# A change to a kernel

A Trainium2 kernel in raw Bass. Each change is traced through the code before it is run; then its result is given, and at the end why.

## The inputs

From the reference program:

~~~python
kernel_name = 'mk_gnn_preln_d2_gnn_r64_66c376'
~~~

The reference program's inputs, by name, type and shape:

~~~text
x: float32 [100000, 48]
src: int32 [25000]
dst: int32 [25000]
edge_attr_32: float32 [25000, 32]
edge_weight: float32 [25000]
L0_gnn_w: float32 [48, 48]
L0_gnn_b: float32 [48]
L1_gnn_W1: float32 [128, 128]
L1_gnn_b1: float32 [128]
L1_gnn_W2: float32 [128, 48]
L1_gnn_b2: float32 [48]
~~~

## The kernel

This version passes the check below.

~~~python
import concourse.bass as bass
from concourse import mybir
from contextlib import ExitStack
N, D, E = 100000, 48, 25000
DE, HID = 32, 128
P = 128
GT = 4
GE = GT * P
NG = -(-E // GE)
SLOTS = 3
AHEAD1, AHEAD2 = 33, 33
ROWS = -(-N // P)
NPAD = ROWS * P
SPARE = GE
TABLE = NPAD + SPARE
CHUNK = 23
NC = ROWS // CHUNK
OUTS = 2 * SLOTS
EPS = 1e-5
def gnn_kernel(nc, x, ids, dst_rows, ew, ea, w, b, w1, b1, w2, b2, out):
    f32, i32 = mybir.dt.float32, mybir.dt.int32
    ALU, ACT, AX = mybir.AluOpType, mybir.ActivationFunctionType, mybir.AxisListType
    assert ROWS % CHUNK == 0 and NC == AHEAD1 + 1 == AHEAD2 + 1
    table = nc.dram_tensor("table", (TABLE, 2 * D), f32, kind="Internal").ap()
    table_parts = table.rearrange("n (k d) -> (n k) d", k=2)
    x_v = x.rearrange("(p r) d -> p (r d)", p=P)
    table_v = table[0:NPAD, :].rearrange("(p r) d -> p (r d)", p=P)
    table_spare = table[NPAD:TABLE, :].rearrange("(p r) d -> p (r d)", p=P)
    out_v = out[0:NPAD, :].rearrange("(p r) d -> p (r d)", p=P)
    out_spare = out[NPAD:TABLE, :].rearrange("(p r) d -> p (r d)", p=P)
    with ExitStack() as ctx:
        def sb(name, shape, dt=f32):
            return ctx.enter_context(nc.sbuf_tensor(name, shape, dt))
        def sem(name):
            return ctx.enter_context(nc.semaphore(name))
        def slot_sems(name):
            return [sem(f"{name}{s}") for s in range(SLOTS)]
        ident = sb("ident", [P, P])
        earlier = sb("earlier", [P, GE])
        spare_i = sb("spare_i", [P, GT], i32)
        spare = sb("spare", [P, GT])
        w_sb = sb("w_sb", [D + 1, D + 1])
        w1_sb = sb("w1_sb", [P, HID])
        w2_sb = sb("w2_sb", [HID, D])
        b1_sb = sb("b1_sb", [1, HID])
        ones = sb("ones", [1, P])
        b_sb = sb("b_sb", [P, D])
        b2_sb = sb("b2_sb", [P, D])
        eps = sb("eps", [P, 1])
        sum_row_all = sb("sum_row_all", [P, NG * GT], i32)
        row_all = sb("row_all", [P, NG * GT], i32)
        tot_all = sb("tot_all", [P, NG * GT * D])
        count_all = sb("count_all", [P, NG * GT])
        idx = sb("idx", [P, SLOTS, 2 * GT], i32)
        weight = sb("weight", [P, SLOTS, GT])
        dst_row = sb("dst_row", [P, SLOTS, GE], i32)
        dst_col = sb("dst_col", [P, SLOTS, GT])
        raw1 = sb("raw1", [P, SLOTS, GT, D])
        raw2 = sb("raw2", [P, SLOTS, GT, 2, 2 * D])
        x1 = sb("x1", [P, SLOTS, 2 * GT, D])
        cat = sb("cat", [P, SLOTS, GT, 2 * D + DE])
        same = sb("same", [P, SLOTS, GT, GE])
        wh = sb("wh", [P, SLOTS, GT, D + 1])
        xc = sb("xc", [P, SLOTS, 2 * GT, D])
        sq = sb("sq", [P, SLOTS, 2 * GT, D])
        var = sb("var", [P, SLOTS, 2 * GT])
        std = sb("std", [P, SLOTS, 2 * GT])
        sumT = sb("sumT", [P, SLOTS, GE])
        row = sb("row", [P, OUTS, GT], i32)
        tot = sb("tot", [P, OUTS, GT * D])
        scratch = sb("scratch", [P, GT, GE], mybir.dt.bfloat16)
        n_before = sb("n_before", [P, GT])
        offset = sb("offset", [P, GT])
        lead = sb("lead", [P, GT])
        row_f = sb("row_f", [P, GT])
        total = sb("total", [P, 2 * GT])
        rstd = sb("rstd", [P, 2 * GT])
        scale = sb("scale", [P, GT])
        bias2 = sb("bias2", [P, SLOTS, GT, D])
        catT = sb("catT", [P, GE])
        hid = sb("hid", [P, GT, HID])
        node_rows = sb("node_rows", [P, SLOTS, CHUNK, 2, D])
        x_rows = sb("x_rows", [P, SLOTS, CHUNK, D])
        zero = sb("zero", [P, SPARE // P * 2 * D])
        def bank(name):
            return ctx.enter_context(nc.psum_tensor(name, [P, GE], f32))
        ps_sum = [bank(f"ps_sum{s}") for s in range(SLOTS)]
        ps_out = [bank(f"ps_out{s}") for s in range(SLOTS)]
        ps_catT = bank("ps_catT")
        ps_hid = bank("ps_hid")
        masks, masks_ready, spare_ready = sem("masks"), sem("masks_ready"), sem("spare_ready")
        consts_loaded, w_loaded, bias_loaded = sem("consts_loaded"), sem("w_loaded"), sem("bias_loaded")
        consts_set, bias_filled = sem("consts_set"), sem("bias_filled")
        zero_ready, spare_stored = sem("zero_ready"), sem("spare_stored")
        vector_step = sem("vector_step")
        pool_turns = sem("pool_turns")
        class Layer:
            def __init__(self, n):
                self.loaded = slot_sems(f"loaded{n}_")
                self.gathered = slot_sems(f"gathered{n}_")
                self.added = sem(f"added{n}")
                self.centred = sem(f"centred{n}")
                self.squared = sem(f"squared{n}")
                self.var_ready = sem(f"var_ready{n}")
                self.std_ready = sem(f"std_ready{n}")
                self.row_ready = sem(f"row_ready{n}")
                self.h_ready = sem(f"h_ready{n}")
                self.summed = sem(f"summed{n}")
                self.sumT_ready = sem(f"sumT_ready{n}")
                self.product = sem(f"product{n}")
                self.tot_ready = sem(f"tot_ready{n}")
                self.staged = sem(f"staged{n}")
        one, two = Layer(1), Layer(2)
        transposed, catT_ready = sem("transposed"), sem("catT_ready")
        hidden, hid_ready = sem("hidden"), sem("hid_ready")
        x_loaded, table_stored = slot_sems("x_loaded"), slot_sems("table_stored")
        x_placed = sem("x_placed")
        rows_loaded, out_stored = slot_sems("rows_loaded"), slot_sems("out_stored")
        out_ready = sem("out_ready")
        def wait(eng, s, value):
            if not isinstance(value, int) or value > 0:
                eng.wait_ge(s, value)
        def steps(eng, start, end, body, turn=SLOTS):
            first = min(end, (start // turn + 1) * turn)
            turns = max(0, end - first) // turn
            for k in range(start, first):
                body(k, k % turn, k // turn)
            if turns:
                with eng.Fori(first // turn, first // turn + turns) as i:
                    for s in range(turn):
                        body(i * turn + s, s, i)
            for k in range(first + turns * turn, end):
                body(k, k % turn, k // turn)
        def begun(g, back=1):
            return not isinstance(g, int) or g >= back
        block = ctx.enter_context(nc.Block())
        @block.sync
        def _(sp):
            sp.dma_start(b_sb[:, :], b.partition_broadcast(P)).then_inc(bias_loaded, 16)
            def load_x(c, s, n):
                wait(sp, x_placed, c - SLOTS + 1)
                sp.dma_start(x_rows[:, s, :, :].rearrange("p r d -> p (r d)"), x_v[:, bass.ts(c, CHUNK * D)])\
                    .then_inc(x_loaded[s], 16)
            def load1(g, s, n):
                wait(sp, one.h_ready, g - SLOTS + 1)
                sp.dma_start(idx[:, s, :], ids[:, bass.ts(g, 2 * GT)]).then_inc(one.loaded[s], 16)
                sp.dma_start(dst_row[:, s, :], dst_rows[bass.ts(g, GE)].partition_broadcast(P)).then_inc(one.loaded[s], 16)
                sp.dma_start(weight[:, s, :], ew[:, bass.ts(g, GT)]).then_inc(one.loaded[s], 16)
            def load_both(g, s, n):
                load_x(g, s, n)
                load1(g, s, n)
            steps(sp, 0, SLOTS, load_both)
            sp.dma_start(b2_sb[:, :], b2.partition_broadcast(P)).then_inc(consts_loaded, 16)
            sp.dma_start(w1_sb[:, :], w1).then_inc(consts_loaded, 16)
            sp.dma_start(w2_sb[:, :], w2).then_inc(consts_loaded, 16)
            sp.dma_start(b1_sb[:, :], b1.rearrange("(a n) -> a n", a=1)).then_inc(consts_loaded, 16)
            sp.wait_ge(masks_ready, 1)
            sp.dma_start(w_sb[0:D, 0:D], w).then_inc(w_loaded, 16)
            steps(sp, SLOTS, AHEAD1, load_both)
            load_x(NC - 1, (NC - 1) % SLOTS, (NC - 1) // SLOTS)
            steps(sp, AHEAD1, NG, load1)
            def load2(g, s, n):
                wait(sp, two.h_ready, g - SLOTS + 1)
                wait(sp, transposed, g - SLOTS + 1)
                sp.dma_start(idx[:, s, :], ids[:, bass.ts(g, 2 * GT)]).then_inc(two.loaded[s], 16)
                sp.dma_start(dst_row[:, s, :], dst_rows[bass.ts(g, GE)].partition_broadcast(P)).then_inc(two.loaded[s], 16)
                sp.dma_start(cat[:, s, :, 2 * D:], ea[:, bass.ts(g, GT), :]).then_inc(two.loaded[s], 16)
            def load_rows(c, s, n):
                wait(sp, out_ready, c - SLOTS + 1)
                sp.dma_start(node_rows[:, s, :, :, :].rearrange("p r k d -> p (r k d)"),
                             table_v[:, bass.ts(c, CHUNK * 2 * D)]).then_inc(rows_loaded[s], 16)
            def load2_rows(g, s, n):
                load2(g, s, n)
                load_rows(g, s, n)
            sp.wait_ge(one.added, 16 * GT * NG)
            steps(sp, 0, AHEAD2, load2_rows)
            load_rows(NC - 1, (NC - 1) % SLOTS, (NC - 1) // SLOTS)
            steps(sp, AHEAD2, NG, load2)
            sp.wait_ge(two.added, 16 * GT * NG)
            for s in range(SLOTS):
                sp.wait_ge(out_stored[s], 16 * len(range(s, NC, SLOTS)))
            sp.wait_ge(spare_stored, 32)
        @block.gpsimd
        def _(pool):
            nc.gpsimd.memset(ident[:, :], 0.0).then_inc(masks, 1)
            nc.gpsimd.memset(earlier[:, :], 1.0).then_inc(masks, 1)
            pool.wait_ge(masks, 2)
            nc.gpsimd.affine_select(out=ident[:, :], in_=ident[:, :], compare_op=ALU.not_equal, fill=1.0,
                                    base=0, pattern=[[-1, P]], channel_multiplier=1).then_inc(masks, 1)
            nc.gpsimd.affine_select(out=earlier[:, :], in_=earlier[:, :], compare_op=ALU.is_gt, fill=0.0,
                                    base=GE - P, pattern=[[-1, GE]], channel_multiplier=1).then_inc(masks, 1)
            pool.wait_ge(masks, 4)
            nc.gpsimd.tensor_copy(w_sb[:, :], ident[0:D + 1, 0:D + 1]).then_inc(masks_ready, 1)
            nc.gpsimd.iota(spare_i[:, :], pattern=[[P, GT]], base=NPAD, channel_multiplier=1).then_inc(spare_ready, 1)
            def gather(source, to, s, column, done):
                pool.indirect_dma_start(to, None, source, bass.IndirectOffsetOnAxis(ap=idx[:, s, column:column + 1], axis=0),
                                        bounds_check=NPAD - 1, oob_is_err=False).then_inc(done, 16)
            def gather1(g, s, n, tiles):
                pool.wait_ge(one.loaded[s], 48 * (n + 1))
                pool.sem_inc(pool_turns, 1)
                for t in tiles:
                    gather(x, raw1[:, s, t, :], s, t, one.gathered[s])
            def gather2(g, s, n, tiles):
                pool.wait_ge(two.loaded[s], 48 * (n + 1))
                pool.sem_inc(pool_turns, 1)
                for t in tiles:
                    gather(table, raw2[:, s, t, 0, :], s, GT + t, two.gathered[s])
                    gather(table, raw2[:, s, t, 1, :], s, t, two.gathered[s])
            def add(to, layer, g, o):
                pool.wait_ge(layer.staged, g + 1)
                wait(pool, layer.added, g * (16 * GT))
                pool.sem_inc(pool_turns, 1)
                for t in range(GT):
                    pool.indirect_dma_start(to, bass.IndirectOffsetOnAxis(ap=row[:, o, t:t + 1], axis=0),
                                            tot[:, o, t * D:(t + 1) * D], None, compute_op=ALU.add).then_inc(layer.added, 16)
            def run_layer(to, layer, gather_group, ahead, start_ready):
                steps(pool, 0, ahead, lambda g, s, n: gather_group(g, s, n, range(GT)))
                start_ready()
                def gather_and_add(k, s, n):
                    for half in range(2):
                        gather_group(k, s, n, range(half * GT // 2, (half + 1) * GT // 2))
                        add(to, layer, k * 2 + (half - 2 * ahead), 2 * s + half)
                steps(pool, ahead, NG, gather_and_add)
                steps(pool, 2 * (NG - ahead), NG, lambda g, o, n: add(to, layer, g, o), turn=OUTS)
            def table_ready():
                for s in range(SLOTS):
                    pool.wait_ge(table_stored[s], 16 * len(range(s, NC, SLOTS)))
                pool.wait_ge(spare_stored, 32)
            def out_started():
                for s in range(SLOTS):
                    pool.wait_ge(out_stored[s], 16 * len(range(s, NC, SLOTS)))
            run_layer(table_parts, one, gather1, AHEAD1, table_ready)
            pool.wait_ge(one.added, 16 * GT * NG)
            run_layer(out, two, gather2, AHEAD2, out_started)
        @block.vector
        def _(dve):
            nc.vector.memset(ones[:, :], 1.0).then_inc(consts_set, 1)
            nc.vector.memset(eps[:, :], EPS).then_inc(consts_set, 1)
            nc.vector.memset(wh[:, :, :, D:D + 1], 1.0).then_inc(consts_set, 1)
            nc.vector.memset(zero[:, :], 0.0).then_inc(zero_ready, 1)
            dve.wait_ge(bias_loaded, 16)
            for s in range(SLOTS):
                nc.vector.tensor_copy(node_rows[:, s, :, 1, :], b_sb[:, :].unsqueeze(1).broadcast_to([P, CHUNK, D]))\
                    .then_inc(bias_filled, 1)
            dve.wait_ge(spare_ready, 1)
            nc.vector.tensor_copy(spare[:, :], spare_i[:, :]).then_inc(consts_set, 1)
            dve.wait_ge(consts_set, 4)
            dve.wait_ge(masks, 4)
            def over_features(a):
                return a.unsqueeze(2).broadcast_to([P, a.shape[1], D])
            def chain(base):
                count = [0]
                def link(instruction):
                    instruction.then_inc(vector_step, 1)
                    count[0] += 1
                    dve.wait_ge(vector_step, base + count[0])
                return link, count
            def compare(s):
                for t in range(GT):
                    last = nc.vector.tensor_scalar(same[:, s, t, :], dst_row[:, s, :], dst_col[:, s, t:t + 1], None, ALU.is_equal)
                return last
            def centre(layer, s, rows, link):
                count = rows.shape[1]
                link(nc.vector.tensor_reduce(total[:, 0:count], rows, AX.X, ALU.add))
                nc.vector.scalar_tensor_tensor(out=xc[:, s, 0:count, :], in0=over_features(total[:, 0:count]), scalar=-1.0 / D,
                                               in1=rows, op0=ALU.mult, op1=ALU.add).then_inc(layer.centred, 1)
            LINKS1 = 8
            def group1(g, s, n):
                link, links = chain(g * LINKS1)
                dve.wait_ge(one.loaded[s], 48 * (n + 1))
                link(nc.vector.tensor_copy(dst_col[:, s, :], idx[:, s, GT:2 * GT]))
                dve.wait_ge(one.gathered[s], 16 * GT * (n + 1))
                centre(one, s, raw1[:, s, :, :], link)
                wait(dve, one.summed, g - SLOTS + 1)
                compare(s)
                for t in range(GT):
                    last = nc.vector.scalar_tensor_tensor(
                        out=scratch[:, t, 0:(t + 1) * P], in0=dst_row[:, s, 0:(t + 1) * P], scalar=dst_col[:, s, t:t + 1],
                        in1=earlier[:, GE - (t + 1) * P:GE], op0=ALU.is_equal, op1=ALU.mult, accum_out=n_before[:, t:t + 1])
                dve.wait_ge(one.squared, g + 1)
                nc.vector.tensor_reduce(var[:, s, 0:GT], sq[:, s, 0:GT, :], AX.X, ALU.add).then_inc(one.var_ready, 1)
                link(last)
                link(nc.vector.tensor_tensor(offset[:, :], dst_col[:, s, :], spare[:, :], ALU.subtract))
                link(nc.vector.scalar_tensor_tensor(out=lead[:, :], in0=n_before[:, :], scalar=0.0, in1=offset[:, :],
                                                    op0=ALU.is_equal, op1=ALU.mult))
                link(nc.vector.tensor_tensor(row_f[:, :], lead[:, :], spare[:, :], ALU.add))
                nc.vector.tensor_copy(row_all[:, bass.ts(g, GT)], row_f[:, :])
                nc.vector.tensor_scalar(sum_row_all[:, bass.ts(g, GT)], row_f[:, :], 2.0, 1.0, ALU.mult, ALU.add)\
                    .then_inc(one.row_ready, 1)
                dve.wait_ge(one.std_ready, g + 1)
                link(nc.vector.reciprocal(rstd[:, 0:GT], std[:, s, 0:GT]))
                link(nc.vector.tensor_tensor(scale[:, :], rstd[:, 0:GT], weight[:, s, :], ALU.mult))
                nc.vector.scalar_tensor_tensor(out=wh[:, s, :, 0:D], in0=xc[:, s, 0:GT, :], scalar=0.0,
                                               in1=over_features(scale[:, :]), op0=ALU.max, op1=ALU.mult).then_inc(one.h_ready, 1)
                assert links[0] == LINKS1, links
            steps(dve, 0, NG, group1)
            dve.wait_ge(consts_loaded, 64)
            def total2(g, s, link):
                link(nc.vector.tensor_tensor(bias2[:, s, :, :], b2_sb[:, :].unsqueeze(1).broadcast_to([P, GT, D]),
                                             over_features(count_all[:, bass.ts(g, GT)]), ALU.mult))
                dve.wait_ge(two.product, g + 1)
                nc.vector.tensor_tensor(tot_all[:, bass.ts(g, GT * D)], ps_out[s][:, 0:GT * D],
                                        bias2[:, s, :, :].rearrange("p t d -> p (t d)"), ALU.add).then_inc(two.tot_ready, 1)
            LINKS2 = 5
            def group2(g, s, n):
                link, links = chain(g * LINKS2 + NG * LINKS1)
                dve.wait_ge(two.loaded[s], 48 * (n + 1))
                link(nc.vector.tensor_copy(dst_col[:, s, :], idx[:, s, GT:2 * GT]))
                dve.wait_ge(two.gathered[s], 32 * GT * (n + 1))
                parts = raw2[:, s, :, :, :].rearrange("p t k d -> p (t k) d")
                link(nc.vector.scalar_tensor_tensor(out=x1[:, s, :, :], in0=parts[:, :, D:2 * D], scalar=0.0,
                                                    in1=parts[:, :, 0:D], op0=ALU.max, op1=ALU.add))
                centre(two, s, x1[:, s, :, :], link)
                wait(dve, two.summed, g - SLOTS + 1)
                compare(s)
                dve.wait_ge(two.squared, g + 1)
                nc.vector.tensor_reduce(var[:, s, :], sq[:, s, :, :], AX.X, ALU.add).then_inc(two.var_ready, 1)
                if begun(g, 2):
                    total2(g - 2, (s - 2) % SLOTS, link)
                else:
                    link(nc.vector.memset(scratch[:, 0, 0:1], 0.0))
                dve.wait_ge(two.std_ready, g + 1)
                link(nc.vector.reciprocal(rstd[:, :], std[:, s, :]))
                for k in range(2):
                    scales = rstd[:, :].rearrange("p (t k) -> p k t", k=2)[:, k, :]
                    last = nc.vector.scalar_tensor_tensor(
                        out=cat[:, s, :, k * D:(k + 1) * D], in0=xc[:, s, :, :].rearrange("p (t k) d -> p k t d", k=2)[:, k, :, :],
                        scalar=0.0, in1=over_features(scales), op0=ALU.max, op1=ALU.mult)
                last.then_inc(two.h_ready, 1)
                assert links[0] == LINKS2, links
            def start_out(c, s, n):
                dve.wait_ge(rows_loaded[s], (n + 1) * 16)
                wait(dve, out_stored[s], n * 16)
                nc.vector.scalar_tensor_tensor(out=x_rows[:, s, :, :], in0=node_rows[:, s, :, 1, :], scalar=0.0,
                                               in1=node_rows[:, s, :, 0, :], op0=ALU.max, op1=ALU.add).then_inc(out_ready, 1)
            def group2_rows(g, s, n):
                group2(g, s, n)
                start_out(g, s, n)
            steps(dve, 0, AHEAD2, group2_rows)
            start_out(NC - 1, (NC - 1) % SLOTS, (NC - 1) // SLOTS)
            steps(dve, AHEAD2, NG, group2)
            link, _ = chain(NG * (LINKS1 + LINKS2))
            for g in (NG - 2, NG - 1):
                total2(g, g % SLOTS, link)
        @block.scalar
        def _(act):
            act.wait_ge(zero_ready, 1)
            act.dma_start(out_spare, zero[:, 0:SPARE // P * D]).then_inc(spare_stored, 16)
            act.dma_start(table_spare, zero[:, :]).then_inc(spare_stored, 16)
            act.wait_ge(consts_set, 4)
            def square(layer, g, s, count):
                act.wait_ge(layer.centred, g + 1)
                nc.scalar.activation(sq[:, s, 0:count, :], xc[:, s, 0:count, :], ACT.Square).then_inc(layer.squared, 1)
            def root(layer, g, s, count):
                act.wait_ge(layer.var_ready, g + 1)
                nc.scalar.activation(std[:, s, 0:count], var[:, s, 0:count], ACT.Sqrt, scale=1.0 / D, bias=eps[:, :])\
                    .then_inc(layer.std_ready, 1)
            def sums(layer, g, s, height):
                act.wait_ge(layer.summed, g + 1)
                wait(act, layer.product, g - SLOTS + 1)
                nc.scalar.activation(sumT[0:height, s, :], ps_sum[s][0:height, :], ACT.Copy).then_inc(layer.sumT_ready, 1)
            def total1(g, s):
                act.wait_ge(one.product, g + 1)
                product = ps_out[s][:, 0:GT * (D + 1)].rearrange("p (t d) -> p t d", t=GT)
                nc.scalar.activation(count_all[:, bass.ts(g, GT)], product[:, :, D], ACT.Copy)
                nc.scalar.activation(tot_all[:, bass.ts(g, GT * D)].rearrange("p (t d) -> p t d", t=GT), product[:, :, 0:D],
                                     ACT.Copy).then_inc(one.tot_ready, 1)
            def stage(layer, rows, g, o):
                act.wait_ge(layer.tot_ready, g + 1)
                act.wait_ge(one.row_ready, g + 1)
                wait(act, layer.added, (g - OUTS + 1) * (16 * GT))
                nc.scalar.activation(row[:, o, :], rows[:, bass.ts(g, GT)], ACT.Copy)
                nc.scalar.activation(tot[:, o, :], tot_all[:, bass.ts(g, GT * D)], ACT.Copy).then_inc(layer.staged, 1)
            def stage_two(layer, rows, k, s, ahead):
                for half in range(2):
                    stage(layer, rows, k * 2 + (half + 4 - 2 * ahead), 2 * ((s + 2) % SLOTS) + half)
            def stage_rest(layer, rows, ahead):
                steps(act, 2 * (NG - ahead), NG, lambda g, o, n: stage(layer, rows, g, o), turn=OUTS)
            def place_x(c, s, n):
                act.wait_ge(x_loaded[s], (n + 1) * 16)
                wait(act, table_stored[s], n * 16)
                nc.scalar.activation(node_rows[:, s, :, 0, :], x_rows[:, s, :, :], ACT.Copy).then_inc(x_placed, 1)
                act.wait_ge(x_placed, c + 1)
                act.dma_start(table_v[:, bass.ts(c, CHUNK * 2 * D)], node_rows[:, s, :, :, :].rearrange("p r k d -> p (r k d)"))\
                    .then_inc(table_stored[s], 16)
            def group1(g, s, n):
                square(one, g, s, GT)
                root(one, g, s, GT)
                if begun(g):
                    sums(one, g - 1, (s - 1) % SLOTS, D + 1)
                if begun(g, 2):
                    total1(g - 2, (s - 2) % SLOTS)
            def group1_x(g, s, n):
                group1(g, s, n)
                place_x(g, s, n)
            def group1_x_stage(g, s, n):
                group1_x(g, s, n)
                stage_two(one, sum_row_all, g, s, AHEAD1)
            def group1_stage(g, s, n):
                group1(g, s, n)
                stage_two(one, sum_row_all, g, s, AHEAD1)
            act.wait_ge(bias_filled, SLOTS)
            steps(act, 0, AHEAD1 - 2, group1_x)
            steps(act, AHEAD1 - 2, AHEAD1, group1_x_stage)
            place_x(NC - 1, (NC - 1) % SLOTS, (NC - 1) // SLOTS)
            steps(act, AHEAD1, NG - 2, group1_stage)
            steps(act, NG - 2, NG, group1)
            total1(NG - 2, (NG - 2) % SLOTS)
            sums(one, NG - 1, (NG - 1) % SLOTS, D + 1)
            total1(NG - 1, (NG - 1) % SLOTS)
            stage_rest(one, sum_row_all, AHEAD1)
            def group2(g, s, n):
                square(two, g, s, 2 * GT)
                root(two, g, s, 2 * GT)
                act.wait_ge(transposed, g + 1)
                nc.scalar.activation(catT[:, :], ps_catT[:, :], ACT.Copy).then_inc(catT_ready, 1)
                if begun(g):
                    sums(two, g - 1, (s - 1) % SLOTS, P)
                act.wait_ge(hidden, g + 1)
                nc.scalar.activation(hid[:, :, :].rearrange("p t d -> p (t d)"), ps_hid[:, :], ACT.Relu).then_inc(hid_ready, 1)
            def store_out(c, s, n):
                act.wait_ge(out_ready, c + 1)
                act.dma_start(out_v[:, bass.ts(c, CHUNK * D)], x_rows[:, s, :, :].rearrange("p r d -> p (r d)"))\
                    .then_inc(out_stored[s], 16)
            def group2_rows(g, s, n):
                group2(g, s, n)
                store_out(g, s, n)
            def group2_rows_stage(g, s, n):
                group2_rows(g, s, n)
                stage_two(two, row_all, g, s, AHEAD2)
            def group2_stage(g, s, n):
                group2(g, s, n)
                stage_two(two, row_all, g, s, AHEAD2)
            steps(act, 0, AHEAD2 - 2, group2_rows)
            steps(act, AHEAD2 - 2, AHEAD2, group2_rows_stage)
            store_out(NC - 1, (NC - 1) % SLOTS, (NC - 1) // SLOTS)
            steps(act, AHEAD2, NG - 2, group2_stage)
            steps(act, NG - 2, NG, group2)
            sums(two, NG - 1, (NG - 1) % SLOTS, P)
            stage_rest(two, row_all, AHEAD2)
        @block.tensor
        def _(pe):
            pe.wait_ge(masks, 4)
            pe.wait_ge(consts_set, 4)
            pe.wait_ge(consts_loaded, 64)
            pe.wait_ge(w_loaded, 16)
            def tile(t, width=P):
                return slice(t * width, (t + 1) * width)
            def node_sums(layer, g, s, left, height):
                for t in range(GT):
                    last = nc.tensor.matmul(ps_sum[s][0:height, :], left[:, t, :], same[:, s, t, :],
                                            start=t == 0, stop=t == GT - 1)
                last.then_inc(layer.summed, 1)
            def product(layer, g, s, right, height, width):
                pe.wait_ge(layer.sumT_ready, g + 1)
                wait(pe, layer.tot_ready, g - SLOTS + 1)
                for t in range(GT):
                    last = nc.tensor.matmul(ps_out[s][:, tile(t, width)], sumT[0:height, s, tile(t)], right,
                                            start=True, stop=True)
                last.then_inc(layer.product, 1)
            def group1(g, s, n):
                pe.wait_ge(one.h_ready, g + 1)
                node_sums(one, g, s, wh[:, s, :, :], D + 1)
                if begun(g):
                    product(one, g - 1, (s - 1) % SLOTS, w_sb[:, :], D + 1, D + 1)
            steps(pe, 0, NG, group1)
            product(one, NG - 1, (NG - 1) % SLOTS, w_sb[:, :], D + 1, D + 1)
            def group2(g, s, n):
                pe.wait_ge(two.h_ready, g + 1)
                for t in range(GT):
                    last = nc.tensor.transpose(ps_catT[:, tile(t)], cat[:, s, t, :], ident[:, :])
                last.then_inc(transposed, 1)
                pe.wait_ge(catT_ready, g + 1)
                for t in range(GT):
                    nc.tensor.matmul(ps_hid[:, tile(t)], catT[:, tile(t)], w1_sb[:, :], start=True, stop=False)
                    last = nc.tensor.matmul(ps_hid[:, tile(t)], ones[:, :], b1_sb[:, :], start=False, stop=True)
                last.then_inc(hidden, 1)
                if begun(g):
                    product(two, g - 1, (s - 1) % SLOTS, w2_sb[:, :], HID, D)
                pe.wait_ge(hid_ready, g + 1)
                node_sums(two, g, s, hid, P)
            steps(pe, 0, NG, group2)
            product(two, NG - 1, (NG - 1) % SLOTS, w2_sb[:, :], HID, D)
def kernel(x, src, dst, edge_attr_32, edge_weight, L0_gnn_w, L0_gnn_b, L1_gnn_W1, L1_gnn_b1, L1_gnn_W2, L1_gnn_b2):
    import numpy as np
    import concourse.bacc as bacc
    from concourse.bass_utils import run_bass_kernel_spmd
    pad = NG * GE - E
    def tiles(a, fill):
        a = np.asarray(a)
        a = np.concatenate([a, np.full((pad,) + a.shape[1:], fill, a.dtype)])
        return np.ascontiguousarray(a.reshape((NG * GT, P) + a.shape[1:]).swapaxes(0, 1))
    src_t, dst_t = (tiles(a, fill).reshape(P, NG, GT) for a, fill in ((src, 0), (dst, N)))
    arrays = {
        "x": np.concatenate([np.asarray(x), np.zeros((NPAD - N, D), np.float32)]),
        "ids": np.ascontiguousarray(np.stack([src_t, dst_t], 2)).reshape(P, NG * 2 * GT),
        "dst_rows": np.concatenate([np.asarray(dst), np.full(pad, N, np.asarray(dst).dtype)]),
        "ew": tiles(edge_weight, 0),
        "ea": tiles(edge_attr_32, 0),
        "w": np.asarray(L0_gnn_w), "b": np.asarray(L0_gnn_b),
        "w1": np.asarray(L1_gnn_W1), "b1": np.asarray(L1_gnn_b1),
        "w2": np.asarray(L1_gnn_W2), "b2": np.asarray(L1_gnn_b2),
    }
    nc = bacc.Bacc("TRN2", target_bir_lowering=False, num_devices=1)
    args = {k: nc.dram_tensor(f"in_{k}", a.shape, mybir.dt.from_np(a.dtype), kind="ExternalInput").ap()
            for k, a in arrays.items()}
    out = nc.dram_tensor("out_rows", (TABLE, D), mybir.dt.float32, kind="ExternalOutput").ap()
    gnn_kernel(nc, **args, out=out)
    r = run_bass_kernel_spmd(nc, [{f"in_{k}": a for k, a in arrays.items()}], core_ids=[0])
    return r.results[0]["out_rows"][:N]
~~~

## The check

Each version is built for the chip and then run in the instruction-level simulator with its race detector on. The run must end, and the outputs must be finite and agree with the reference within bounds. A version can fail by a data race, a semaphore race, a deadlock, NaN or inf, wrong values, a read of memory that it has not written, or a refusal by the build. The simulator fills memory that was never written with NaN and refuses most reads of bytes that still belong to an earlier tile.

## Change 1, to the kernel above

~~~diff
--- before.py
+++ after.py
@@ -7,8 +7,8 @@
 GT = 4
 GE = GT * P
 NG = -(-E // GE)
-SLOTS = 3
-AHEAD1, AHEAD2 = 33, 33
+SLOTS = 4
+AHEAD1, AHEAD2 = 32, 32
 ROWS = -(-N // P)
 NPAD = ROWS * P
 SPARE = GE
@@ -20,7 +20,7 @@
 def gnn_kernel(nc, x, ids, dst_rows, ew, ea, w, b, w1, b1, w2, b2, out):
     f32, i32 = mybir.dt.float32, mybir.dt.int32
     ALU, ACT, AX = mybir.AluOpType, mybir.ActivationFunctionType, mybir.AxisListType
-    assert ROWS % CHUNK == 0 and NC == AHEAD1 + 1 == AHEAD2 + 1
+    assert ROWS % CHUNK == 0 and max(AHEAD1, AHEAD2) <= NC and AHEAD1 % SLOTS == AHEAD2 % SLOTS == 0
     table = nc.dram_tensor("table", (TABLE, 2 * D), f32, kind="Internal").ap()
     table_parts = table.rearrange("n (k d) -> (n k) d", k=2)
     x_v = x.rearrange("(p r) d -> p (r d)", p=P)
@@ -59,13 +59,13 @@
         raw2 = sb("raw2", [P, SLOTS, GT, 2, 2 * D])
         x1 = sb("x1", [P, SLOTS, 2 * GT, D])
         cat = sb("cat", [P, SLOTS, GT, 2 * D + DE])
-        same = sb("same", [P, SLOTS, GT, GE])
+        same = sb("same", [P, 2, GT, GE])
         wh = sb("wh", [P, SLOTS, GT, D + 1])
         xc = sb("xc", [P, SLOTS, 2 * GT, D])
         sq = sb("sq", [P, SLOTS, 2 * GT, D])
         var = sb("var", [P, SLOTS, 2 * GT])
         std = sb("std", [P, SLOTS, 2 * GT])
-        sumT = sb("sumT", [P, SLOTS, GE])
+        sumT = sb("sumT", [P, 2, GE])
         row = sb("row", [P, OUTS, GT], i32)
         tot = sb("tot", [P, OUTS, GT * D])
         scratch = sb("scratch", [P, GT, GE], mybir.dt.bfloat16)
@@ -84,8 +84,8 @@
         zero = sb("zero", [P, SPARE // P * 2 * D])
         def bank(name):
             return ctx.enter_context(nc.psum_tensor(name, [P, GE], f32))
-        ps_sum = [bank(f"ps_sum{s}") for s in range(SLOTS)]
-        ps_out = [bank(f"ps_out{s}") for s in range(SLOTS)]
+        ps_sum = [bank(f"ps_sum{s}") for s in range(2)]
+        ps_out = [bank(f"ps_out{s}") for s in range(2)]
         ps_catT = bank("ps_catT")
         ps_hid = bank("ps_hid")
         masks, masks_ready, spare_ready = sem("masks"), sem("masks_ready"), sem("spare_ready")
@@ -131,6 +131,15 @@
                         body(i * turn + s, s, i)
             for k in range(first + turns * turn, end):
                 body(k, k % turn, k // turn)
+        def phases(eng, body, *flags):
+            cuts = sorted({0, NG, *(c for f in flags for c in f)})
+            for a, z in zip(cuts, cuts[1:]):
+                on = [f[0] <= a < f[1] for f in flags]
+                steps(eng, a, z, lambda k, s, n: body(k, s, n, *on))
+        def chunks(g, ahead):
+            if isinstance(g, int) and g == ahead:
+                return [(c, c % SLOTS, c // SLOTS) for c in range(ahead, NC)]
+            return []
         def begun(g, back=1):
             return not isinstance(g, int) or g >= back
         block = ctx.enter_context(nc.Block())
@@ -146,10 +155,14 @@
                 sp.dma_start(idx[:, s, :], ids[:, bass.ts(g, 2 * GT)]).then_inc(one.loaded[s], 16)
                 sp.dma_start(dst_row[:, s, :], dst_rows[bass.ts(g, GE)].partition_broadcast(P)).then_inc(one.loaded[s], 16)
                 sp.dma_start(weight[:, s, :], ew[:, bass.ts(g, GT)]).then_inc(one.loaded[s], 16)
-            def load_both(g, s, n):
-                load_x(g, s, n)
+            def load_both(g, s, n, with_x=True):
+                for chunk in chunks(g, AHEAD1):
+                    load_x(*chunk)
                 load1(g, s, n)
-            steps(sp, 0, SLOTS, load_both)
+                if with_x:
+                    load_x(g, s, n)
+            for g in range(SLOTS):
+                load_both(g, g, 0)
             sp.dma_start(b2_sb[:, :], b2.partition_broadcast(P)).then_inc(consts_loaded, 16)
             sp.dma_start(w1_sb[:, :], w1).then_inc(consts_loaded, 16)
             sp.dma_start(w2_sb[:, :], w2).then_inc(consts_loaded, 16)
@@ -157,8 +170,7 @@
             sp.wait_ge(masks_ready, 1)
             sp.dma_start(w_sb[0:D, 0:D], w).then_inc(w_loaded, 16)
             steps(sp, SLOTS, AHEAD1, load_both)
-            load_x(NC - 1, (NC - 1) % SLOTS, (NC - 1) // SLOTS)
-            steps(sp, AHEAD1, NG, load1)
+            steps(sp, AHEAD1, NG, lambda g, s, n: load_both(g, s, n, False))
             def load2(g, s, n):
                 wait(sp, two.h_ready, g - SLOTS + 1)
                 wait(sp, transposed, g - SLOTS + 1)
@@ -169,13 +181,14 @@
                 wait(sp, out_ready, c - SLOTS + 1)
                 sp.dma_start(node_rows[:, s, :, :, :].rearrange("p r k d -> p (r k d)"),
                              table_v[:, bass.ts(c, CHUNK * 2 * D)]).then_inc(rows_loaded[s], 16)
-            def load2_rows(g, s, n):
+            def load2_rows(g, s, n, with_rows):
+                for chunk in chunks(g, AHEAD2):
+                    load_rows(*chunk)
                 load2(g, s, n)
-                load_rows(g, s, n)
+                if with_rows:
+                    load_rows(g, s, n)
             sp.wait_ge(one.added, 16 * GT * NG)
-            steps(sp, 0, AHEAD2, load2_rows)
-            load_rows(NC - 1, (NC - 1) % SLOTS, (NC - 1) // SLOTS)
-            steps(sp, AHEAD2, NG, load2)
+            phases(sp, load2_rows, (0, AHEAD2))
             sp.wait_ge(two.added, 16 * GT * NG)
             for s in range(SLOTS):
                 sp.wait_ge(out_stored[s], 16 * len(range(s, NC, SLOTS)))
@@ -257,7 +270,7 @@
                 return link, count
             def compare(s):
                 for t in range(GT):
-                    last = nc.vector.tensor_scalar(same[:, s, t, :], dst_row[:, s, :], dst_col[:, s, t:t + 1], None, ALU.is_equal)
+                    last = nc.vector.tensor_scalar(same[:, s % 2, t, :], dst_row[:, s, :], dst_col[:, s, t:t + 1], None, ALU.is_equal)
                 return last
             def centre(layer, s, rows, link):
                 count = rows.shape[1]
@@ -271,7 +284,7 @@
                 link(nc.vector.tensor_copy(dst_col[:, s, :], idx[:, s, GT:2 * GT]))
                 dve.wait_ge(one.gathered[s], 16 * GT * (n + 1))
                 centre(one, s, raw1[:, s, :, :], link)
-                wait(dve, one.summed, g - SLOTS + 1)
+                wait(dve, one.summed, g - 1)
                 compare(s)
                 for t in range(GT):
                     last = nc.vector.scalar_tensor_tensor(
@@ -299,7 +312,7 @@
                 link(nc.vector.tensor_tensor(bias2[:, s, :, :], b2_sb[:, :].unsqueeze(1).broadcast_to([P, GT, D]),
                                              over_features(count_all[:, bass.ts(g, GT)]), ALU.mult))
                 dve.wait_ge(two.product, g + 1)
-                nc.vector.tensor_tensor(tot_all[:, bass.ts(g, GT * D)], ps_out[s][:, 0:GT * D],
+                nc.vector.tensor_tensor(tot_all[:, bass.ts(g, GT * D)], ps_out[s % 2][:, 0:GT * D],
                                         bias2[:, s, :, :].rearrange("p t d -> p (t d)"), ALU.add).then_inc(two.tot_ready, 1)
             LINKS2 = 5
             def group2(g, s, n):
@@ -311,7 +324,7 @@
                 link(nc.vector.scalar_tensor_tensor(out=x1[:, s, :, :], in0=parts[:, :, D:2 * D], scalar=0.0,
                                                     in1=parts[:, :, 0:D], op0=ALU.max, op1=ALU.add))
                 centre(two, s, x1[:, s, :, :], link)
-                wait(dve, two.summed, g - SLOTS + 1)
+                wait(dve, two.summed, g - 1)
                 compare(s)
                 dve.wait_ge(two.squared, g + 1)
                 nc.vector.tensor_reduce(var[:, s, :], sq[:, s, :, :], AX.X, ALU.add).then_inc(two.var_ready, 1)
@@ -333,12 +346,13 @@
                 wait(dve, out_stored[s], n * 16)
                 nc.vector.scalar_tensor_tensor(out=x_rows[:, s, :, :], in0=node_rows[:, s, :, 1, :], scalar=0.0,
                                                in1=node_rows[:, s, :, 0, :], op0=ALU.max, op1=ALU.add).then_inc(out_ready, 1)
-            def group2_rows(g, s, n):
+            def group2_rows(g, s, n, with_rows):
+                for chunk in chunks(g, AHEAD2):
+                    start_out(*chunk)
                 group2(g, s, n)
-                start_out(g, s, n)
-            steps(dve, 0, AHEAD2, group2_rows)
-            start_out(NC - 1, (NC - 1) % SLOTS, (NC - 1) // SLOTS)
-            steps(dve, AHEAD2, NG, group2)
+                if with_rows:
+                    start_out(g, s, n)
+            phases(dve, group2_rows, (0, AHEAD2))
             link, _ = chain(NG * (LINKS1 + LINKS2))
             for g in (NG - 2, NG - 1):
                 total2(g, g % SLOTS, link)
@@ -357,11 +371,11 @@
                     .then_inc(layer.std_ready, 1)
             def sums(layer, g, s, height):
                 act.wait_ge(layer.summed, g + 1)
-                wait(act, layer.product, g - SLOTS + 1)
-                nc.scalar.activation(sumT[0:height, s, :], ps_sum[s][0:height, :], ACT.Copy).then_inc(layer.sumT_ready, 1)
+                wait(act, layer.product, g - 1)
+                nc.scalar.activation(sumT[0:height, s % 2, :], ps_sum[s % 2][0:height, :], ACT.Copy).then_inc(layer.sumT_ready, 1)
             def total1(g, s):
                 act.wait_ge(one.product, g + 1)
-                product = ps_out[s][:, 0:GT * (D + 1)].rearrange("p (t d) -> p t d", t=GT)
+                product = ps_out[s % 2][:, 0:GT * (D + 1)].rearrange("p (t d) -> p t d", t=GT)
                 nc.scalar.activation(count_all[:, bass.ts(g, GT)], product[:, :, D], ACT.Copy)
                 nc.scalar.activation(tot_all[:, bass.ts(g, GT * D)].rearrange("p (t d) -> p t d", t=GT), product[:, :, 0:D],
                                      ACT.Copy).then_inc(one.tot_ready, 1)
@@ -383,33 +397,28 @@
                 act.wait_ge(x_placed, c + 1)
                 act.dma_start(table_v[:, bass.ts(c, CHUNK * 2 * D)], node_rows[:, s, :, :, :].rearrange("p r k d -> p (r k d)"))\
                     .then_inc(table_stored[s], 16)
-            def group1(g, s, n):
+            def group1(g, s, n, with_x, with_stage):
+                for chunk in chunks(g, AHEAD1):
+                    place_x(*chunk)
                 square(one, g, s, GT)
                 root(one, g, s, GT)
+                if with_x:
+                    place_x(g, s, n)
                 if begun(g):
                     sums(one, g - 1, (s - 1) % SLOTS, D + 1)
                 if begun(g, 2):
                     total1(g - 2, (s - 2) % SLOTS)
-            def group1_x(g, s, n):
-                group1(g, s, n)
-                place_x(g, s, n)
-            def group1_x_stage(g, s, n):
-                group1_x(g, s, n)
-                stage_two(one, sum_row_all, g, s, AHEAD1)
-            def group1_stage(g, s, n):
-                group1(g, s, n)
-                stage_two(one, sum_row_all, g, s, AHEAD1)
+                if with_stage:
+                    stage_two(one, sum_row_all, g, s, AHEAD1)
             act.wait_ge(bias_filled, SLOTS)
-            steps(act, 0, AHEAD1 - 2, group1_x)
-            steps(act, AHEAD1 - 2, AHEAD1, group1_x_stage)
-            place_x(NC - 1, (NC - 1) % SLOTS, (NC - 1) // SLOTS)
-            steps(act, AHEAD1, NG - 2, group1_stage)
-            steps(act, NG - 2, NG, group1)
+            phases(act, group1, (0, AHEAD1), (AHEAD1 - 2, NG - 2))
             total1(NG - 2, (NG - 2) % SLOTS)
             sums(one, NG - 1, (NG - 1) % SLOTS, D + 1)
             total1(NG - 1, (NG - 1) % SLOTS)
             stage_rest(one, sum_row_all, AHEAD1)
-            def group2(g, s, n):
+            def group2(g, s, n, with_rows, with_stage):
+                for chunk in chunks(g, AHEAD2):
+                    store_out(*chunk)
                 square(two, g, s, 2 * GT)
                 root(two, g, s, 2 * GT)
                 act.wait_ge(transposed, g + 1)
@@ -418,24 +427,15 @@
                     sums(two, g - 1, (s - 1) % SLOTS, P)
                 act.wait_ge(hidden, g + 1)
                 nc.scalar.activation(hid[:, :, :].rearrange("p t d -> p (t d)"), ps_hid[:, :], ACT.Relu).then_inc(hid_ready, 1)
+                if with_rows:
+                    store_out(g, s, n)
+                if with_stage:
+                    stage_two(two, row_all, g, s, AHEAD2)
             def store_out(c, s, n):
                 act.wait_ge(out_ready, c + 1)
                 act.dma_start(out_v[:, bass.ts(c, CHUNK * D)], x_rows[:, s, :, :].rearrange("p r d -> p (r d)"))\
                     .then_inc(out_stored[s], 16)
-            def group2_rows(g, s, n):
-                group2(g, s, n)
-                store_out(g, s, n)
-            def group2_rows_stage(g, s, n):
-                group2_rows(g, s, n)
-                stage_two(two, row_all, g, s, AHEAD2)
-            def group2_stage(g, s, n):
-                group2(g, s, n)
-                stage_two(two, row_all, g, s, AHEAD2)
-            steps(act, 0, AHEAD2 - 2, group2_rows)
-            steps(act, AHEAD2 - 2, AHEAD2, group2_rows_stage)
-            store_out(NC - 1, (NC - 1) % SLOTS, (NC - 1) // SLOTS)
-            steps(act, AHEAD2, NG - 2, group2_stage)
-            steps(act, NG - 2, NG, group2)
+            phases(act, group2, (0, AHEAD2), (AHEAD2 - 2, NG - 2))
             sums(two, NG - 1, (NG - 1) % SLOTS, P)
             stage_rest(two, row_all, AHEAD2)
         @block.tensor
@@ -448,14 +448,14 @@
                 return slice(t * width, (t + 1) * width)
             def node_sums(layer, g, s, left, height):
                 for t in range(GT):
-                    last = nc.tensor.matmul(ps_sum[s][0:height, :], left[:, t, :], same[:, s, t, :],
+                    last = nc.tensor.matmul(ps_sum[s % 2][0:height, :], left[:, t, :], same[:, s % 2, t, :],
                                             start=t == 0, stop=t == GT - 1)
                 last.then_inc(layer.summed, 1)
             def product(layer, g, s, right, height, width):
                 pe.wait_ge(layer.sumT_ready, g + 1)
-                wait(pe, layer.tot_ready, g - SLOTS + 1)
-                for t in range(GT):
-                    last = nc.tensor.matmul(ps_out[s][:, tile(t, width)], sumT[0:height, s, tile(t)], right,
+                wait(pe, layer.tot_ready, g - 1)
+                for t in range(GT):
+                    last = nc.tensor.matmul(ps_out[s % 2][:, tile(t, width)], sumT[0:height, s % 2, tile(t)], right,
                                             start=True, stop=True)
                 last.then_inc(layer.product, 1)
             def group1(g, s, n):
~~~

### Trace

1. The hunks in order:
   - Constants: SLOTS 3→4, both AHEADs 33→32, so OUTS is 8. The assert is reworded.
   - `same` and `sumT` get 2 slots. `ps_sum` and `ps_out` get 2 banks each.
   - New helpers `phases` and `chunks`.
   - sync: `load1` now comes before `load_x`. The chunks past AHEAD are loaded at g == 32. Layer 2 goes through `phases`.
   - vector: `same[:, s % 2]`, `ps_out[s % 2]`, `summed` waits of `g - 1`, and `start_out` of the extra chunks before group 32.
   - scalar: `sumT`/`ps_sum`/`ps_out` by `s % 2`, `product` wait `g - 1`, `place_x` between `root` and `sums`, and the group variants folded into flags.
   - tensor: `s % 2` indices and `tot_ready` wait `g - 1`.

2. Numbers. ROWS = 782, NC = 34, NG = 49. The assert holds: 34 × 23 = 782, 32 ≤ 34, 32 % 4 = 0. PSUM needs 2+2+1+1 = 6 banks of 8. The slot semaphores are 8 families of 4, and the total comes to about 74, below the 256 on the core, of which some are reserved.

3. SBUF bytes per partition. The large ones are tot_all 37632, node_rows 35328, x_rows 17664, same 16384, raw2 12288, dst_row 8192, cat 8192, x1, xc, sq and tot at 6144 each, sumT 4096 and scratch 4096. With raw1, wh, bias2, catT, hid, earlier, zero and the small ones, the sum is about 191400. Against roughly 208 KiB (212992) it fits, with about 21 KB spare.

4. Do the loops cover every group once?
   - sync and vector cuts are 0, 32, 49. `steps(0,32)` unrolls 0..3 and loops i = 1..7. `steps(32,49)` has first = 36, so 32..35 are unrolled, i = 9..11 covers 36..47, then 48.
   - scalar cuts are 0, 30, 32, 47, 49: 0..3, loop 4..27, 28, 29; 30, 31; 32..35, loop 36..43, 44..46; 47, 48.
   - g = 32 is a Python int on all three engines, so `chunks` returns (32,0,8) and (33,1,8) exactly once per layer and engine. The lambda's `on` is used inside its own `steps` call, so late binding does not bite.

5. Parity. The slot is g % 4, so s % 2 = g % 2, and `(s - 1) % SLOTS`, `(s - 2) % SLOTS` and `g % SLOTS` keep the right parity. In the loops s remains a Python int.

6. Is `same` overwritten early? Group g writes `same[g%2]`, last read by `node_sums(g-2)`. `wait(dve, one.summed, g - 1)` asks exactly g-1 increments: g = 2 needs 1, g = 48 needs 47. It is skipped for 0 and 1. At the layer change, group 0 of layer two waits on `two.loaded`, which sync issues only after `one.added` reaches 64·49, past all layer-one work. Ordered. `wh[s]`, last read at g-4, is covered by the same wait.

7. sumT and ps_sum. `sums(g)` waits product ≥ g-1, so `product(g-2)` has finished reading `sumT[g%2]`. `node_sums(g)` overwrites `ps_sum[g%2]`, read by `sums(g-2)`. PE ran `product(g-2)` in iteration g-1 behind `sumT_ready` ≥ g-1, which comes from that read. This holds in layer two as well, where product(g-1) precedes node_sums(g).

8. ps_out. `product(g)` waits tot_ready ≥ g-1, so total g-2 has left the bank. In layer one `count_all`'s read precedes the incrementing read on ScalarE, whose queue the Trainium skill's PSUM page calls strict FIFO. A reader of group g-2 and a writer of g-1 use different banks, so no bank collision.

9. Can the tighter waits form a cycle in layer one? Scalar iteration g does sums(g-1), needing summed(g-1) and product(g-3); product(g-3) is PE iteration g-2 and needs total1(g-5). product(g-1), in PE iteration g, needs total1(g-3), done in scalar iteration g-1, which waits only on product(g-3). DVE group g needs node_sums(g-2), behind product(g-4), which needs only sums(g-4) and older totals. Each dependency points backward.

10. Layer two. DVE group g calls total2(g-2), needing product(g-2) in PE iteration g-1. That needs sums(g-2) from scalar iteration g-1 and total2(g-4) from DVE iteration g-2. Scalar iteration g-1 also needs hidden(g-1), produced before product(g-2), and `out_ready` ≥ g, given at the end of DVE iteration g-1. No circle. `hid` is rewritten only after sums(g-1) saw summed(g-1), so its old reader is done.

11. Staging indices. Scalar g stages k = 2g-60+half, starting at 0 for g = 30 and ending at 33 for g = 46; `stage_rest` starts at 2·17 = 34. Its slot 2((s+2)%4)+half equals k % 8, since -30 ≡ 2 mod 4. Pool adds 2g-64+half in slot 2s+half, 0..33 over g = 32..48, then 34..48 with turn 8 (34 is slot 2). They match. tot_ready k+1 asks at most 34 at g = 46, where 45 totals exist.

12. Staging against adding: stage 2g-60 needs add(2g-68), which is in pool group g-2. Pool group g's first add needs stages 2g-64 from scalar g-2, which depends on no gather of g. Backward again.

13. Extra chunks, layer one. Sync at g = 32 does load_x(32) and (33), waiting x_placed ≥ 29 and 30; earlier placements give 32. Scalar then places both before `square(32)`. Pool stops in `table_ready` after gathers 0..31, wanting 9, 9, 8, 8 stores; these come without gather 32. Does the stop block scalar 30 or 31? Their stages 0..3 need no adds. Closed.

14. Extra chunks, layer two. load_rows(33) waits out_ready ≥ 30. start_out(33) waits rows_loaded[1] ≥ 144 and out_stored[1] ≥ 128, i.e. chunks 1..29, stored by scalar iteration 29. Scalar stores 32 and 33 at the head of iteration 32, before pool group 32 is required.

15. Moved `place_x`. It waits x_loaded[s] and table_stored[s] ≥ 16n, and its DMA follows `x_placed` ≥ c+1, with c in strict order 0..33. x_rows is reloaded after x_placed ≥ c-3. Sync iteration g needs only h_ready ≥ g-3 first, so loading cannot be stuck behind it. `bias_filled` is awaited at 4, and the fill loop makes 4.

16. Do slot semaphores ever hold transfers of two groups or chunks at once? load1(g) follows h_ready of g-4, behind DVE's loaded and gathered waits; each store on a slot follows a wait for the previous one. No mixed increments. Sync's final waits total 9, 9, 8, 8 stores.

17. Forecast: no fault found. The riskiest access is DVE's `compare` into the two-slot `same`, closed by `wait(dve, ..., g - 1)`. Next is PE's write to `ps_sum[s % 2]`, closed by the `sumT_ready` wait one iteration earlier. A pass is expected.

Verdict before the run: it passes the check (chance of passing: 91 in 100).

### Result

The version passed the check.

## Why change 1 passed

A near version deadlocked:

~~~text
DeadlockException: Deadlock detected!
simulate(): machine quiescent with 24 timeline(s) still parked — deadlock:
  Core 0: DVE waits for PL, PL waits for ACT, ACT waits for DVE.
  The program has branches, so an instruction said to be still to come may never run.
  Core 0: DVE is stuck at I-2649 (TensorReduce, kernel.py:269): gathered1_0 (Sem116) is 512 and must be >= 576. PL I-731 (DMACopy, kernel.py:201) would add 16, but comes 4 instructions after I-726, where PL is stuck; 11 more instructions would add to it.
  Core 0: PL is stuck at I-726 (EventSemaphore, just after kernel.py:201): table_stored0 (Sem160) is 128 and must be >= 144. ACT I-3913 (DMACopy, kernel.py:388) would ad
~~~

From that version to this one (the hunks that bear on the fault; 5 others are left out):

~~~diff
--- before.py
+++ after.py
@@ -137,4 +137,8 @@
                 on = [f[0] <= a < f[1] for f in flags]
                 steps(eng, a, z, lambda k, s, n: body(k, s, n, *on))
+        def chunks(g, ahead):
+            if isinstance(g, int) and g == ahead:
+                return [(c, c % SLOTS, c // SLOTS) for c in range(ahead, NC)]
+            return []
         def begun(g, back=1):
             return not isinstance(g, int) or g >= back
@@ -153,4 +157,6 @@
                 sp.dma_start(weight[:, s, :], ew[:, bass.ts(g, GT)]).then_inc(one.loaded[s], 16)
             def load_both(g, s, n, with_x=True):
+                for chunk in chunks(g, AHEAD1):
+                    load_x(*chunk)
                 load1(g, s, n)
                 if with_x:
@@ -164,6 +170,6 @@
             sp.wait_ge(masks_ready, 1)
             sp.dma_start(w_sb[0:D, 0:D], w).then_inc(w_loaded, 16)
-            steps(sp, SLOTS, NC, load_both)
-            steps(sp, NC, NG, load1)
+            steps(sp, SLOTS, AHEAD1, load_both)
+            steps(sp, AHEAD1, NG, lambda g, s, n: load_both(g, s, n, False))
             def load2(g, s, n):
                 wait(sp, two.h_ready, g - SLOTS + 1)
@@ -389,4 +399,6 @@
                     .then_inc(table_stored[s], 16)
             def group1(g, s, n, with_x, with_stage):
+                for chunk in chunks(g, AHEAD1):
+                    place_x(*chunk)
                 square(one, g, s, GT)
                 root(one, g, s, GT)
@@ -400,5 +412,5 @@
                     stage_two(one, sum_row_all, g, s, AHEAD1)
             act.wait_ge(bias_filled, SLOTS)
-            phases(act, group1, (0, NC), (AHEAD1 - 2, NG - 2))
+            phases(act, group1, (0, AHEAD1), (AHEAD1 - 2, NG - 2))
             total1(NG - 2, (NG - 2) % SLOTS)
             sums(one, NG - 1, (NG - 1) % SLOTS, D + 1)
~~~

The risky place is the turn from group 31 to 32. Pool gathers groups 0..31, then `table_ready` waits for `16 * len(range(s, NC, SLOTS))`: 144, 144, 128, 128, so chunks 32 and 33 must be stored before group 32 is gathered.

In this version ScalarE runs `for chunk in chunks(g, AHEAD1): place_x(*chunk)` at the head of `group1(32)`, before `square` waits for anything from that group. Sync loads both chunks ahead of `load1(32)`, needing `x_placed` of only 29 and 30.

The near version used `phases(act, group1, (0, NC), ...)`, which put `place_x(32)` behind `square` and `root` of group 32. The message shows the ring. DVE needs `gathered1_0` at 576 (9 groups of 64) and has 512. Pool, before those gathers, needs `table_stored0` at 144 and has 128, and the missing 16 is chunk 32's store by ACT. ACT waits for DVE, likely in `square(32)` for `centred`, since the printed message is cut off.

Layer two has the same shape with `out_started` and `store_out`, and this version stores its extra chunks at the head of `group2(32)`; the near version's layer-two lines are not printed, and its run stopped in layer one. The deciding rule comes from the code and the message: in-order streams must not wait for work placed behind what they gate.

On a chip. No chip run of this version is shown, and a pass in the simulator leaves that open.

The trace in hindsight. The forecast was right, and step 13 decided it: it counted 9, 9, 8, 8 stores and saw that "these come without gather 32". Step 14 did the same for layer two. Step 17 ranked `same` as riskiest and left this turn out.

Three supporting statements are false. Step 4 gives sync and vector the cuts 0, 32, 49 and says `chunks` fires once "per layer and engine". For vector both fit only layer two; for sync the cuts fit only layer two, while `chunks` fires once in each layer. In layer one sync unrolls 0..3 by a plain `for` and then runs `steps(sp, SLOTS, AHEAD1, load_both)`, which unrolls 4..7 and loops 8..31, and vector runs `steps(dve, 0, NG, group1)`, where group 32 is inside the loop and `chunks` is never called. Every group is still covered once. Step 9 says scalar iteration g-1 "waits only on product(g-3)"; that iteration also waits on `centred`, `var_ready`, `summed` and, with x, `x_loaded` and `table_stored`. Step 15 says sync iteration g "needs only h_ready ≥ g-3 first"; `load_x(g-1)` stands ahead with `x_placed` ≥ g-4, and at g = 32 the chunk loads need 29 and 30. Those waits point backward, so the conclusions stand.

The pass settles, for the simulator, the doubts about two-slot buffers, staging and space.

To carry over. When a change lowers how many groups run ahead of a full-table wait, count the chunks that wait needs and check that each engine that loads, places or stores a remaining one does so before it waits for anything from a group gathered behind that wait.
